# A change to a kernel

A Trainium2 kernel in raw Bass. Each change is traced through the code before it is run; then its result is given, and at the end why.

## The inputs

The reference program's inputs, by name, type and shape:

~~~text
x: float32 [128, 32, 256]
ctx_1024: float32 [128, 257, 256]
L0_xattn_Wq: float32 [256, 256]
L0_xattn_bq: float32 [256]
L0_xattn_Wk: float32 [256, 256]
L0_xattn_bk: float32 [256]
L0_xattn_Wv: float32 [256, 256]
L0_xattn_bv: float32 [256]
L0_xattn_Wo: float32 [256, 256]
L0_xattn_bo: float32 [256]
L0_attn_q_w: float32 [256, 256]
L0_attn_q_b: float32 [256]
L0_attn_k_w: float32 [256, 256]
L0_attn_k_b: float32 [256]
L0_attn_v_w: float32 [256, 256]
L0_attn_v_b: float32 [256]
L0_attn_o_w: float32 [256, 256]
L0_attn_o_b: float32 [256]
L0_attn_qn_scale: float32 [256]
L0_attn_kn_scale: float32 [256]
L0_ffn_gate_w: float32 [256, 8]
L0_ffn_gate_b: float32 [8]
L0_ffn_w1: float32 [8, 256, 1024]
L0_ffn_b1: float32 [8, 1024]
L0_ffn_w2: float32 [8, 1024, 256]
L0_ffn_b2: float32 [8, 256]
~~~

## The kernel

This version passes the check below. Parts that the changes do not touch are left out, as marked.

~~~python
from contextlib import ExitStack
import numpy as np
import concourse.bass as bass
from concourse import mybir
F32 = mybir.dt.float32
F32R = mybir.dt.float32r
BF16 = mybir.dt.bfloat16
I32 = mybir.dt.int32
ALU = mybir.AluOpType
ACT = mybir.ActivationFunctionType
AX = mybir.AxisListType
P = 128
B, L, D = 128, 32, 256
# ... lines 14 to 16 left out
C = D // P
TB = P // L
T = B * L // P
# ... lines 20 to 57 left out
HI, LO = 0, 1
# ... lines 59 to 62 left out
def build(nc, a, out):
    ctx = ExitStack()
    with ctx:
        def sb(name, shape, dt=F32):
            return ctx.enter_context(nc.sbuf_tensor(name, shape, dt))
# ... lines 68 to 72 left out
        wq, wk, wv, wo, av, ao = (sb(n, [P, C, D]) for n in ("wq", "wk", "wv", "wo", "av", "ao"))
        aqk = sb("aqk", [P, C, 2 * D])
        gw = sb("gw", [P, C, E])
        const = sb("const", [P, NCONST])
        wk_p, wv_p, av_p = (sb(n, [P, 2, C, D], F32R) for n in ("wk_p", "wv_p", "av_p"))
        b_qz = sb("b_qz", [P, C, 2])
        aqk_p = sb("aqk_p", [P, 2, C, 2 * D], F32R)
# ... lines 80 to 82 left out
        qn, kn = sb("qn", [P, C]), sb("kn", [P, C])
# ... lines 84 to 89 left out
        vlast = sb("vlast", [P, T, C, TB])
# ... lines 91 to 93 left out
        qz = sb("qz", [P, 2, C, TB, 2, L])
        nmx, esum, rsum = sb("nmx", [P, MT]), sb("esum", [P, MT]), sb("rsum", [P, MT])
        prob = sb("prob", [P, MT, S])
# ... lines 97 to 103 stand in the diff
        qbd2 = sb("qbd2", [P, C, HH, P])
        v2a = sb("v2a", [P, H, HD + 1])
        th, tabs, sneg = (sb(n, [P, 2 * D]) for n in ("th", "tabs", "sneg"))
# ... lines 107 to 141 left out
        spare_c = spare.rearrange("p (c n) -> p c n", c=C)
        counts = gather[:, 0, 0, 0:E]
        sh_heads = shared[:, 0:H * (HD + 1)].rearrange("p (h d) -> p h d", d=HD + 1)
        names = """const_in wq_in wkv_in weights_in bf_consts scaled zeroed last_in nlast_done bk_done vlast_done last_ps
# ... lines 146 to 152 stand in the diff
            slot_step slot_done sent slots_init slots_zero away_done top_done
            th_done relu_done tabs_done sneg_exp
            y_in0 y_in1 x_in0 x_in1 w1_in0 w1_in1 w2_in0 w2_in1 ffb_in ffb_ps ffb_done wk_in wv_in dt_ps dt_evac h_ps hid_done eo_ps eo_done et_ps fin_done fin_out0 fin_out1
            wparts_hi wparts_done ctx_hi ctx_parts y1T_hi y1T_parts
# ... lines 157 to 160 left out
        def settle(eng):
            eng.sem_inc(s["settled"], 1)
# ... lines 163 to 167 left out
        def tiles(body):
            for i in range(T + 2):
                body(i, i % 2)
        def stages(i):
            return i <= T - 2, i <= T - 1, 1 <= i <= T, 2 <= i
# ... lines 173 to 176 left out
        def once(t, n=0):
            return t == n
        def norms_ahead(i):
            return i <= T - 3
        @block.sync
        def _(sp):
            def load_ctx(t, r):
                sp.wait_ge(s["ctx_parts"], floor0(TB * t + 2 * r - 2))
                b = TB * t + 2 * r
# ... lines 186 to 200 left out
            def load_weights():
                for dst, src in ((qn, "qn"), (kn, "kn")):
                    sp.dma_start(dst[:, :], a[src].rearrange("(c p) -> p c", c=C),
                                 allow_slow_non_contiguous=True).then_inc(s["weights_in"], 16)
                for dst, src in ((aqk[:, :, 0:D], "q_w"), (aqk[:, :, D:2 * D], "k_w"), (av[:], "v_w"), (wo[:], "Wo"),
                                 (ao[:], "o_w"), (gw[:], "gate_w")):
                    sp.dma_start(dst, a[src].rearrange("(c p) n -> p c n", c=C)).then_inc(s["weights_in"], 16)
                for dst, src in ((r_o[:, :], "bo"), (r_v2[:, :], "v_b"), (r_o2[:, :], "o_b"),
                                 (r_qk[:, 0:D], "q_b"), (r_qk[:, D:2 * D], "k_b"), (r_g[:, :], "gate_b")):
                    sp.dma_start(dst, a[src].partition_broadcast(P)).then_inc(s["weights_in"], 16)
# ... lines 211 to 217 left out
            def body(i, half):
                q, xa, s1, s2 = stages(i)
# ... lines 220 to 231 left out
                if s1 and xa:
                    sp.wait_ge(s["x1_done"], i)
# ... lines 234 to 247 left out
                if s2:
                    sp.wait_ge(s["x2_done"], i - 1)
                    sp.dma_start(out[bass.ds(P * (i - 2), P), :], row[:, D:2 * D]).then_inc(s["x2_out"], 16)
            tiles(body)
            sp.wait_ge(s["sent"], 16 * T)
# ... lines 253 to 275 left out
            sp.wait_ge(s["x2_out"], 16 * T)
        @block.tensor
        def _(pe):
            mm = nc.tensor.matmul
            def last_rows():
                pe.wait_ge(s["wv_in"], 16)
                pe.wait_ge(s["last_in"], 16)
                for c in range(C):
                    for n in range(C):
                        last = mm(sh_c[:, c], wv[:, n, c * P:(c + 1) * P], lastT[:, n, :], start=n == 0, stop=n == C - 1)
                last.then_inc(s["last_ps"], 1)
# ... lines 287 to 297 left out
            def keys(t, j):
                b, g = TB * t + j, j % 2
                pe.wait_ge(s["ctx_parts"], b + 1)
                pe.wait_ge(s["k_evac"], b)
                for c in range(C):
                    for n in range(C):
                        for x, y in PASSES:
                            last = mm(kps[:, c, :], wk_p[:, x, n, c * P:(c + 1) * P], ctx_p[:, g, y, n, :],
                                      start=(n, x) == (0, LO), stop=(n, y) == (C - 1, LO))
                last.then_inc(s["k_done"], 1)
            def values(t, j, aside=None):
                b, g = TB * t + j, j % 2
                pe.wait_ge(s["v_evac"], b)
                if aside is not None:
                    self_ready(aside)
                for c in range(C):
                    for n in range(C):
                        for at, (x, y) in enumerate(PASSES):
                            last = mm(vps[:, c, :], ctx_p[:, g, x, n, c * P:(c + 1) * P], wv_p[:, y, n, :],
                                      start=(n, x) == (0, LO), stop=(n, y) == (C - 1, LO))
                            if (n, at) == (C - 1, len(PASSES) - 1) and c == C - 1:
                                last.then_inc(s["v_done"], 1)
                            if aside is not None:
                                self_head((c * C + n) * len(PASSES) + at)
            def scores(t, j, half):
                b = TB * t + j
                pe.wait_ge(s["qT_done"], t + 1)
                if b == 0:
                    pe.wait_ge(s["bk_done"], 1)
                pe.wait_ge(s["k_evac"], b + 1)
# ... lines 328 to 334 stand in the diff
                        last = mm(score[64 * e:64 * e + 64, m, 0:S],
                                  qz[rows, half, e, j, :, :].rearrange("p h q -> p (h q)"),
                                  kT[rows, b_slot(j), e, :], start=True, stop=True)
# ... lines 338 to 341 left out
            def transpose_probs(t, j):
                b = TB * t + j
# ... lines 344 to 351 left out
            def weighted_values(t, j):
                b = TB * t + j
                pe.wait_ge(s["v_evac"], b + 1)
                if j == 0:
                    pe.wait_ge(s["ext_step"], floor0(2 * t))
# ... lines 357 to 367 left out
            def project_out(x, w, ready, count, t, done):
                pe.wait_ge(s[ready], count)
                for c in range(C):
                    last = mm(shared[:, 0:D], x[:, c, :], w[:, c, :], start=c == 0, stop=c == C - 1)
                last.then_inc(s[done], 1)
            def transpose_rows(x, ready, t, done, to):
                pe.wait_ge(s[ready], t + 1)
                for c in range(C):
                    last = nc.tensor.transpose(to[:, c], x[:, c * P:(c + 1) * P], k["ident"])
                last.then_inc(s[done], 1)
            def project_qk(t):
                if once(t):
                    pe.wait_ge(s["wparts_done"], 5)
                pe.wait_ge(s["y1T_parts"], t + 1)
# ... lines 382 to 386 left out
            def project_v2(t):
                pe.wait_ge(s["y1T_parts"], t + 1)
                for c in range(C):
                    for x, y in PASSES:
                        last = mm(spare, y1T_p[:, x, c, :], av_p[:, y, c, :],
                                  start=(c, x) == (0, LO), stop=(c, y) == (C - 1, LO))
                last.then_inc(s["v2_ps"], 1)
# ... lines 394 to 411 left out
            def self_head(h):
                for j in range(TB):
# ... lines 414 to 423 left out
            def gate(t):
                pe.wait_ge(s["y2T_done"], t + 1)
                for c in range(C):
                    last = mm(shared[:, 0:E], y2T[:, c, :], gw[:, c, :], start=c == 0, stop=c == C - 1)
                last.then_inc(s["g_ps"], 1)
            def positions(t):
                pe.wait_ge(s["oh_done"], t + 1)
                pe.wait_ge(s["seen_done"], t + 1)
                pe.wait_ge(s["ext_step"], min(2 * t + 6, 2 * T))
                pe.wait_ge(s["bf_consts"], 2)
                mm(counts, tri_bf[:, :], oh[:, :], start=True, stop=False)
                mm(counts, ones_bf[:, :], seen[:, :], start=False, stop=True).then_inc(s["cum_ps"], 1)
            reader = ["const_in", 16]
            def turn(sem_name, count):
                pe.wait_ge(s[reader[0]], reader[1])
                reader[:] = sem_name, count
            def spare_free(xa, t, j):
                if xa:
                    pe.wait_ge(s["exp_done"], 2 * (TB * t + j) + 1)
            turn("xnT_done", 1)
            transpose_queries(0)
            turn("qT_done", 1)
# ... lines 446 to 451 left out
            def body(i, half):
                q, xa, s1, s2 = stages(i)
                t1, t2 = i - 1, i - 2
# ... lines 455 to 466 stand in the diff
                    (2, 2): s2 and (lambda: (turn("x2_step", 3 * t2 + 1), project_out(att2, ao, "att2_done", t2 + 1, t2, "o2_ps"))),
# ... lines 468 to 475 stand in the diff
                        between[j, place]()
                for j in range(TB):
                    ahead = xa and (j < TB - 1 or q)
                    ta, ja = (i, j + 1) if j < TB - 1 else (i + 1, 0)
                    if xa:
# ... lines 481 to 485 left out
                    if ahead:
                        values(ta, ja, t2 if j == 1 and s2 else None)
                    short(j, 2)
                    if xa:
                        transpose_probs(i, j)
                    short(j, 3)
                    if xa:
# ... lines 493 to 500 left out
            positions(T - 1)
# ... lines 502 to 504 left out
            turn("dt_evac", 0)
# ... lines 506 to 558 left out
        def _(act):
            af = nc.scalar.activation
# ... lines 561 to 568 left out
            def copy_rows(dst, src, ready, t, done):
                act.wait_ge(s[ready], t + 1)
                af(dst, src, ACT.Copy).then_inc(s[done], 1)
            def even_heads(dst, src, ready, count, done):
                act.wait_ge(s[ready], count)
                af(dst[:, :, :], src, ACT.Copy, scale=k["even"]).then_inc(s[done], 1)
            def queries(t, half):
                act.wait_ge(s["q_ps"], t + 1)
                act.wait_ge(s["s_done"], floor0(2 * TB * (t - 1)))
                for c in range(C):
                    for h, heads in ((0, "even"), (1, "odd")):
                        last = af(qz[:, half, c, :, h, :], sh_c[:, c].rearrange("p (j q) -> p j q", j=TB), ACT.Identity,
                                  bias=b_qz[:, c, h:h + 1], scale=k[heads])
                last.then_inc(s["qT_done"], 1)
            def exps(t, j):
                b = TB * t + j
                for c in range(C):
                    act.wait_ge(s["max_done"], 2 * b + c + 1)
                    for g in range(2):
                        m = 2 * c + g
                        last = af(prob[:, m, :], score[:, m, 0:S], ACT.Exp, bias=nmx[:, m:m + 1], scale=1.0,
                                  accum_out=esum[:, m:m + 1])
                    last.then_inc(s["exp_done"], 1)
            def keys(t, j):
                b = TB * t + j
                act.wait_ge(s["k_done"], b + 1)
                act.wait_ge(s["s_done"], floor0(2 * (b - 1)))
                for c in range(C):
                    last = af(kT[:, j % 2, c, 0:SM], kps[:, c, :], ACT.Identity, bias=b_k[:, c:c + 1], scale=1.0)
                last.then_inc(s["k_evac"], 1)
            def context_hi(t, j):
                b, r, g = TB * t + j, j // 2, j % 2
                act.wait_ge(ctx_in[r], 16 * C * (t + 1))
                act.wait_ge(s["v_done"], floor0(b - 1))
                for c in range(C):
                    last = af(ctx_p[:, g, HI, c, :], ctxT[:, r, c, g, 0:SM], ACT.Identity, bias=nlast[:, c, b:b + 1], scale=1.0)
                last.then_inc(s["ctx_hi"], 1)
            def values(t, j):
                b = TB * t + j
                act.wait_ge(s["v_done"], b + 1)
                act.wait_ge(s["pv_done"], floor0(b - 1))
                af(vv[:, j % 2], vps[:, :, :], ACT.Copy).then_inc(s["v_evac"], 1)
            def probsT(t, j):
                b = TB * t + j
                if j == 2:
                    act.wait_ge(s["pt_done"], 2 * b + 1)
# ... lines 615 to 620 stand in the diff
                af(sq[:, :], y1[:, :], ACT.Square, scale=float(1 / np.sqrt(D)), accum_out=msq[:, 0:1]).then_inc(s["sq_done"], 1)
            def sigmoid_tanh(t):
                act.wait_ge(s["s2_ps"], t + 1)
                act.wait_ge(s["pv2_ps"], t)
                af(th[:, :], shared[:, :], ACT.Tanh, scale=float(SCALE / 2)).then_inc(s["th_done"], 1)
                af(sneg[:, :], shared[:, :], ACT.Relu, scale=-1.0).then_inc(s["relu_done"], 1)
            def sigmoid_abs(t):
                act.wait_ge(s["th_done"], t + 1)
                af(tabs[:, :], th[:, :], ACT.Abs).then_inc(s["tabs_done"], 1)
            def sigmoid_exp(t):
                act.wait_ge(s["relu_done"], t + 1)
                af(sneg[:, :], sneg[:, :], ACT.Exp, scale=float(-SCALE)).then_inc(s["sneg_exp"], 1)
            def gate_exp(t):
                act.wait_ge(s["logit_done"], t + 1)
                act.wait_ge(s["route_step"], floor0(5 * t))
                af(ex[:, :], logit[:, :], ACT.Exp, bias=nlm[:, 0:1], scale=1.0, accum_out=se[:, 0:1]).then_inc(s["ex_done"], 1)
            def weight_hi(part, full):
                af(part, full, ACT.Copy).then_inc(s["wparts_hi"], 1)
            act.wait_ge(s["wk_in"], 16 * 4)
            weight_hi(wk_p[:, HI], wk[:, :, :])
            copy_rows(xnT[:, :, :], sh_c, "qt_ps", 0, "xnT_done")
# ... lines 642 to 644 left out
            weight_hi(wv_p[:, HI], wv[:, :, :])
# ... lines 646 to 651 left out
            def body(i, half):
                q, xa, s1, s2 = stages(i)
                t1, t2 = i - 1, i - 2
                for j in range(TB):
                    ahead = xa and (j < TB - 1 or q)
                    ta, ja = (i, j + 1) if j < TB - 1 else (i + 1, 0)
                    if j == 3 and once(i):
                        act.wait_ge(s["scaled"], 2 * C)
                        weight_hi(aqk_p[:, HI, 0], aqk[:, 0, :])
                        weight_hi(aqk_p[:, HI, 1], aqk[:, 1, :])
# ... lines 662 to 673 stand in the diff
                        sigmoid_tanh(t2)
                    if j == 2 and s2:
                        act.wait_ge(s["o2_ps"], t2)
                        copy_rows(att2[:, :, :], spare_c, "at2_ps", t2, "att2_done")
                    if j == 1 and s1:
                        squares(t1)
                    if j == 3 and s2:
                        copy_rows(y2T[:, :, :], sh_c, "y2t_ps", t2, "y2T_done")
                    if ahead:
                        values(ta, ja)
                    if j == 0 and s2:
# ... lines 685 to 692 stand in the diff
                        copy_rows(xnT[:, :, :], sh_c, "qt_ps", i + 1, "xnT_done")
                    if j == 2 and s1:
# ... lines 695 to 700 stand in the diff
            af(ffb[:, :], kps[:, 0, 0:E * (FT + C)], ACT.Copy).then_inc(s["ffb_done"], 1)
            act.wait_ge(s["ffb_done"], 1)
            def hidden(e):
                act.wait_ge(s["eo_ps"], e)
                for f in range(FT):
                    if f % 3 == 0:
                        act.wait_ge(s["h_ps"], 3 * e + f // 3 + 1)
                    af(hid[:, f, :], hps[f // 3][:, f % 3, :], ACT.Gelu_apprx_tanh,
                       bias=b1[:, bass.ds(e, 1), f:f + 1].rearrange("p a b -> p (a b)"), scale=1.0).then_inc(s["hid_done"], 1)
            hidden(0)
            for e in range(1, E):
                hidden(e)
# ... lines 713 to 730 stand in the diff
                settle(dve)
                v.bn_aggr(mv[n][:, :], stat[n][:, :]).then_inc(s[step], 1)
                dve.wait_ge(s[step], base + 2)
            def norm_x(t):
                dve.wait_ge(s["xq_in"], 16 * (t + 1))
                norm_stats(xq[:, :], "q", "xn_stat", 3 * t)
                dve.wait_ge(s["xn_pow"], t)
                v.tensor_scalar(ve["q"][:, :], mv["q"][:, 1:2], 1e-5, None, ALU.add).then_inc(s["xn_stat"], 1)
            def norm_x_apply(t):
                dve.wait_ge(s["xn_pow"], t + 1)
                dve.wait_ge(s["qt_ps"], t)
                v.tensor_scalar(xn[:, :], xq[:, :], mv["q"][:, 0:1], rstd["q"][:, 0:1], ALU.subtract, ALU.mult
                                ).then_inc(s["xn_done"], 1)
            def weight_lo(lo, full, hi, count):
                dve.wait_ge(s["wparts_hi"], count)
                v.tensor_tensor(lo, full, hi.bitcast(F32), ALU.subtract).then_inc(s["wparts_done"], 1)
            def context_lo(t, j):
                b, r, g = TB * t + j, j // 2, j % 2
                dve.wait_ge(s["ctx_hi"], b + 1)
                for c in range(C):
                    last = v.scalar_tensor_tensor(ctx_p[:, g, LO, c, :], ctxT[:, r, c, g, 0:SM], nlast[:, c, b:b + 1],
                                                  ctx_p[:, g, HI, c, :].bitcast(F32), ALU.add, ALU.subtract)
                last.then_inc(s["ctx_parts"], 1)
            def maxima(t, j):
                b = TB * t + j
                for c in range(C):
                    dve.wait_ge(s["s_done"], 2 * b + c + 1)
                    v.tensor_reduce(nmx[:, 2 * c:2 * c + 2], score[:, 2 * c:2 * c + 2, 0:S], AX.X, ALU.max, negate=True
                                    ).then_inc(s["max_done"], 1)
            def normalise(t, j):
                b = TB * t + j
                for c in range(C):
# ... lines 763 to 765 left out
                    for g in range(2):
                        m = 2 * c + g
                        last = v.tensor_scalar(prob[:, m, 0:SM], prob[:, m, 0:SM], rsum[:, m:m + 1], None, ALU.mult)
                    last.then_inc(s["norm_done"], 1)
            def probsT(t, j):
                b = TB * t + j
                dve.wait_ge(s["pt_done"], 2 * b + 1)
                v.tensor_copy(probT[:, 0, :, :].rearrange("p n x -> p (n x)"), score[:, 0, :]).then_inc(s["pta_evac"], 1)
            def extract(t):
                dve.wait_ge(s["pv_done"], TB * (t + 1))
                dve.wait_ge(s["o1_ps"], t)
                if once(t):
                    dve.wait_ge(s["vlast_done"], C)
                v.scalar_tensor_tensor(att[:, :, :].rearrange("p c (j q) -> p c j q", j=TB),
                                       gather[:, :, 0, :].rearrange("p c (j q) -> p c j q", j=TB), k["even"],
                                       vlast[:, t, :, :].unsqueeze(3).to_broadcast([P, C, TB, L]), ALU.mult, ALU.add
                                       ).then_inc(s["ext_step"], 1)
                dve.wait_ge(s["ext_step"], 2 * t + 1)
                v.scalar_tensor_tensor(att[:, :, :], gather[:, :, 1, :], k["odd"], att[:, :, :], ALU.mult, ALU.add
                                       ).then_inc(s["ext_step"], 1)
            def last_values():
                dve.wait_ge(s["last_ps"], 1)
                for c in range(C):
                    v.tensor_scalar(vlast[:, :, c, :], sh_c[:, c].rearrange("p (t j) -> p t j", j=TB), b_v[:, c:c + 1], None,
                                    ALU.add).then_inc(s["vlast_done"], 1)
            def residual1(t):
                dve.wait_ge(s["o1_ps"], t + 1)
                dve.wait_ge(s["xrb_done"], t + 1)
                dve.wait_ge(s["x1b_done"], t)
                v.tensor_tensor(x1[:, :], shared[:, 0:D], xr[:, :], ALU.add).then_inc(s["x1_step"], 1)
            def residual1_stats(t):
                dve.wait_ge(s["x1_step"], 3 * t + 1)
                v.bn_stats(stat["1"][:, :], x1[:, :]).then_inc(s["x1_step"], 1)
            def residual1_mean(t):
                dve.wait_ge(s["x1_step"], 3 * t + 2)
                settle(dve)
                v.bn_aggr(mv["1"][:, :], stat["1"][:, :]).then_inc(s["x1_step"], 1)
                dve.wait_ge(s["x1_step"], 3 * t + 3)
                v.tensor_scalar(ve["1"][:, :], mv["1"][:, 1:2], 1e-5, None, ALU.add).then_inc(s["x1_done"], 1)
            def norm1(t):
# ... lines 806 to 811 stand in the diff
                v.scalar_tensor_tensor(qk[:, :], shared[:, :], rrms[:, 0:1], r_qk[:, :], ALU.mult, ALU.add
                                       ).then_inc(s["qk_done"], 1)
                dve.wait_ge(s["qk_done"], t + 1)
                v.tensor_tensor(qkc[:, :].rearrange("p (h d) -> p h d", d=HD), qk[:, :].rearrange("p (h d) -> p h d", d=HD),
                                k["cos"].unsqueeze(1).to_broadcast([P, 2 * H, HD]), ALU.mult).then_inc(s["qkc_done"], 1)
                v.tensor_tensor(pairs(qks)[:, :, :, 1], pairs(qk)[:, :, :, 0], sines(1), ALU.mult).then_inc(s["qks_odd"], 1)
            def rope_add(t):
                dve.wait_ge(s["qkc_done"], t + 1)
                dve.wait_ge(s["qks_done"], t + 1)
                dve.wait_ge(s["qks_odd"], t + 1)
                v.tensor_tensor(qk[:, :], qkc[:, :], qks[:, :], ALU.add).then_inc(s["rope_done"], 1)
            def evac_v2(t):
                dve.wait_ge(s["v2_ps"], t + 1)
                v.tensor_tensor(v2a[:, :, 0:HD], spare.rearrange("p (h d) -> p h d", d=HD),
                                r_v2[:, :].rearrange("p (h d) -> p h d", d=HD), ALU.add).then_inc(s["v2_done"], 1)
            def sigmoid_product(t):
                dve.wait_ge(s["sneg_exp"], t + 1)
                dve.wait_ge(s["tabs_done"], t + 1)
                v.scalar_tensor_tensor(th[:, :], tabs[:, :], 1.0, sneg[:, :], ALU.add, ALU.mult).then_inc(s["sig_flat"], 1)
            def inverse2(t):
                dve.wait_ge(s["pv2_ps"], t + 1)
                v.tensor_scalar(ssum[:, :], sh_heads[:, :, HD], 2e-8, None, ALU.add).then_inc(s["ssum_step"], 1)
                dve.wait_ge(s["ssum_step"], 2 * t + 1)
                v.reciprocal(rsum2[:, :], ssum[:, :]).then_inc(s["ssum_step"], 1)
            def weigh2(t):
                dve.wait_ge(s["ssum_step"], 2 * t + 2)
                dve.wait_ge(s["at2_ps"], t)
                v.tensor_tensor(att2n[:, :].rearrange("p (h d) -> p h d", d=HD), sh_heads[:, :, 0:HD],
                                rsum2[:, :].unsqueeze(2).to_broadcast([P, H, HD]), ALU.mult).then_inc(s["att2n_done"], 1)
            def residual2(t):
                dve.wait_ge(s["o2_ps"], t + 1)
                if once(t):
                    dve.wait_ge(s["slots_zero"], 16 * (E * CAP // P))
                dve.wait_ge(s["sent"], 16 * t)
                dve.wait_ge(s["x2_out"], 16 * t)
                v.tensor_tensor(row[:, D:2 * D], shared[:, 0:D], x1b[:, :], ALU.add).then_inc(s["x2_step"], 1)
            def residual2_stats(t):
                dve.wait_ge(s["x2_step"], 3 * t + 1)
                v.bn_stats(stat["2"][:, :], row[:, D:2 * D]).then_inc(s["x2_step"], 1)
            def residual2_mean(t):
                dve.wait_ge(s["x2_step"], 3 * t + 2)
                settle(dve)
                v.bn_aggr(mv["2"][:, :], stat["2"][:, :]).then_inc(s["x2_step"], 1)
                dve.wait_ge(s["x2_step"], 3 * t + 3)
                v.tensor_scalar(ve["2"][:, :], mv["2"][:, 1:2], 1e-5, None, ALU.add).then_inc(s["x2_done"], 1)
            def norm2(t):
                dve.wait_ge(s["x2_pow"], t + 1)
                v.tensor_scalar(row[:, 0:D], row[:, D:2 * D], mv["2"][:, 0:1], rstd["2"][:, 0:1], ALU.subtract, ALU.mult
                                ).then_inc(s["y2_done"], 1)
            def logits(t):
                dve.wait_ge(s["g_ps"], t + 1)
                v.tensor_tensor(logit[:, :], shared[:, 0:E], r_g[:, :], ALU.add).then_inc(s["route_step"], 1)
                dve.wait_ge(s["route_step"], 5 * t + 1)
                v.tensor_reduce(nlm[:, :], logit[:, :], AX.X, ALU.max, negate=True).then_inc(s["logit_done"], 1)
            def choose(t):
# ... lines 867 to 869 left out
                v.tensor_scalar(pr[:, :], ex[:, :], rse[:, 0:1], None, ALU.mult).then_inc(s["route_step"], 1)
# ... lines 871 to 873 left out
                v.scalar_tensor_tensor(eqr[:, :], pr[:, :], row[:, 2 * D:2 * D + 1], k["rank"], ALU.is_equal, ALU.mult
# ... lines 875 to 880 left out
            def position(t):
                dve.wait_ge(s["cum_ps"], t + 1)
                dve.wait_ge(s["oh_done"], t + 1)
                v.tensor_tensor(cumoh[:, :], counts, oh[:, :], ALU.mult).then_inc(s["cum_read"], 1)
                v.tensor_tensor(seen[:, :], seen[:, :], oh[:, :], ALU.add).then_inc(s["seen_done"], 1)
                dve.wait_ge(s["cum_read"], t + 1)
                v.tensor_reduce(pos[:, :], cumoh[:, :], AX.X, ALU.add).then_inc(s["pos_done"], 1)
            v.memset(qbd2[:], 0.0).then_inc(s["zeroed"], 1)
            norm_x(0)
            norm_x_apply(0)
# ... lines 891 to 894 left out
            v.tensor_scalar(nlast[:, :, :], lastT[:, :, :], -1.0, None, ALU.mult).then_inc(s["nlast_done"], 1)
            dve.wait_ge(s["wk_in"], 16 * 4)
            weight_lo(wk_p[:, LO], wk[:, :, :], wk_p[:, HI], 1)
            context_lo(0, 0)
            dve.wait_ge(s["bq_in"], 16 * 4)
            for h, heads in ((0, "even"), (1, "odd")):
                v.tensor_scalar(b_qz[:, :, h], b_q[:, :], k[heads], None, ALU.mult).then_inc(s["bq_done"], 1)
            dve.wait_ge(s["wv_in"], 16)
            weight_lo(wv_p[:, LO], wv[:, :, :], wv_p[:, HI], 2)
# ... lines 904 to 908 left out
            context_lo(0, 1)
            dve.wait_ge(s["wkv_in"], 16 * 5)
            v.tensor_copy(kT[:, :, :, SM:S], b_k[:, :].unsqueeze(1).unsqueeze(3).to_broadcast([P, 2, C, 1])
                          ).then_inc(s["bk_done"], 1)
# ... lines 913 to 971 stand in the diff
            def dispatched(e):
                dve.wait_ge(s["dt_ps"], e + 1)
                dve.wait_ge(s["h_ps"], floor0(3 * e))
                v.tensor_copy(disp[:, :, :].rearrange("p c n -> p (c n)"), dps).then_inc(s["dt_evac"], 1)
            def expert(i, r, after=True):
# ... lines 977 to 987 left out
                v.scalar_tensor_tensor(fa[:, r, :], kps[:, 0, :], x_a[:, r, D:D + 1], x_a[:, r, 0:D],
                                       ALU.mult, ALU.add)
                v.scalar_tensor_tensor(fb[:, r, :], vps[0:CR, 0, :], x_b[:, r, D:D + 1], x_b[:, r, 0:D],
                                       ALU.mult, ALU.add).then_inc(s["fin_done"], 1)
# ... lines 992 to 1002 left out
        @block.gpsimd
        def _(pool):
            g = nc.gpsimd
# ... lines 1006 to 1019 stand in the diff
            def rms(t):
                pool.wait_ge(s["sq_done"], t + 1)
                settle(pool)
                g.tensor_scalar(mse[:, :], msq[:, :], 1e-8, None, ALU.add).then_inc(s["rms_step"], 1)
                pool.wait_ge(s["rms_step"], t + 1)
                g.tensor_tensor(rrms[:, :], mse[:, :], k["mhalf"], ALU.pow).then_inc(s["rrms_done"], 1)
            def rope_sin(t):
                pool.wait_ge(s["qk_done"], t + 1)
                g.tensor_tensor(pairs(qks)[:, :, :, 0], pairs(qk)[:, :, :, 1], sines(0), ALU.mult).then_inc(s["qks_done"], 1)
            def residual_bias2(t):
                pool.wait_ge(s["y1_done"], t + 1)
                pool.wait_ge(s["x2_step"], floor0(3 * (t - 1) + 1))
                g.tensor_tensor(x1b[:, :], x1[:, :], r_o2[:, :], ALU.add).then_inc(s["x1b_done"], 1)
            def slot_numbers(t):
                pool.wait_ge(s["top_done"], t + 1)
                settle(pool)
                g.tensor_scalar(first[:, :], top[:, :], -float(CAP), float(E * CAP - 1), ALU.mult, ALU.add
# ... lines 1037 to 1040 left out
                settle(pool)
# ... lines 1042 to 1044 left out
                g.tensor_tensor(off[:, :], slot[:, :], away[:, :], ALU.subtract).then_inc(s["slot_step"], 1)
                pool.wait_ge(s["slot_step"], 7 * t + 5)
                settle(pool)
                g.tensor_scalar(kept[:, :], pos[:, :], float(CAP), off[:, 0:1], ALU.is_le, ALU.mult).then_inc(s["slot_step"], 1)
# ... lines 1049 to 1052 left out
                settle(pool)
# ... lines 1054 to 1057 left out
            def send(t):
                if once(t):
                    pool.wait_ge(s["slots_zero"], 16 * (E * CAP // P))
                pool.wait_ge(s["y2_done"], t + 1)
                settle(pool)
                g.indirect_dma_start(out=slots, out_offset=bass.IndirectOffsetOnAxis(sloti[:, 0:1], 0), in_=row[:, :],
                                     in_offset=None, bounds_check=E * CAP - 1, oob_is_err=False).then_inc(s["sent"], 16)
            pool.wait_ge(s["const_in"], 16)
            g.tensor_copy(away[:, :], k["token"]).then_inc(s["away_done"], 1)
            power("q", "xn_stat", 3, 0, "xn_pow")
# ... lines 1068 to 1095 stand in the diff
            for i in range(0, E // 2):
                for r in range(2):
                    pool.wait_ge(s["fin_done"], 2 * i + r + 1)
                    settle(pool)
# ... lines 1100 to 1104 left out
def kernel(x, ctx_1024, L0_xattn_Wq, L0_xattn_bq, L0_xattn_Wk, L0_xattn_bk, L0_xattn_Wv, L0_xattn_bv, L0_xattn_Wo,
# ... lines 1106 to 1111 left out
    arrays = {
        "x": np.asarray(x).reshape(B * L, D), "ctxT": ctxT, "lastT": ctxT[:, :, S - 1], "const": constants(),
        "Wq": np.asarray(L0_xattn_Wq).T, "Wk": np.asarray(L0_xattn_Wk).T, "Wv": np.asarray(L0_xattn_Wv).T,
        "Wo": np.asarray(L0_xattn_Wo).T, "q_w": np.asarray(L0_attn_q_w).T, "k_w": np.asarray(L0_attn_k_w).T,
        "v_w": np.asarray(L0_attn_v_w).T, "o_w": np.asarray(L0_attn_o_w).T,
        "bq": L0_xattn_bq, "bk": L0_xattn_bk, "bv": L0_xattn_bv, "bo": L0_xattn_bo,
        "q_b": L0_attn_q_b, "k_b": L0_attn_k_b, "v_b": L0_attn_v_b, "o_b": L0_attn_o_b,
        "qn": L0_attn_qn_scale, "kn": L0_attn_kn_scale, "gate_w": L0_ffn_gate_w, "gate_b": L0_ffn_gate_b,
# ... lines 1120 to 1129 left out
~~~

## The check

Each version is built for the chip and then run in the instruction-level simulator with its race detector on. The run must end, and the outputs must be finite and agree with the reference within bounds. A version can fail by a data race, a semaphore race, a deadlock, NaN or inf, wrong values, a read of memory that it has not written, or a refusal by the build. The simulator fills memory that was never written with NaN and refuses most reads of bytes that still belong to an earlier tile.

## Change 1, to the kernel above

~~~diff
--- before.py
+++ after.py
@@ -97,7 +97,6 @@
         probT = sb("probT", [P, C, 2, HH * L])
         att = sb("att", [P, C, P])
         xr, x1, x1b, y1, sq = (sb(n, [P, D]) for n in ("xr", "x1", "x1b", "y1", "sq"))
-        y1T = sb("y1T", [P, C, P])
         y1T_p = sb("y1T_p", [P, 2, C, P], F32R)
         qk, qkc, qks = sb("qk", [P, 2 * D]), sb("qkc", [P, 2 * D]), sb("qks", [P, 2 * D])
         qkT = sb("qkT", [P, 2 * C, P])
@@ -146,7 +145,7 @@
             xq_in bq_in xr_in xn_stat xn_pow xn_done qt_ps xnT_done q_ps qT_done bq_done
             k_done k_evac v_done v_evac s_done max_done exp_done rsum_done norm_done
             pt_done pta_evac ptb_evac pv_done ext_step
-            xrb_done o1_ps x1_step x1_done x1_pow y1_done sq_done rms_step rrms_done x1b_done y1t_ps y1T_done
+            xrb_done o1_ps x1_step x1_done x1_pow y1_done sq_done rms_step rrms_done x1b_done y1t_ps
             qk_ps qk_done qkc_done qks_done qks_odd rope_done v2_ps v2_done qkt_ps qkT_done qbd2_in s2_ps sig_flat
             pv2_ps ssum_step att2n_done at2_ps att2_done o2_ps x2_step x2_done x2_pow y2_done x2_out
             y2t_ps y2T_done g_ps route_step logit_done ex_done oh_done cum_ps pos_step cum_read seen_done pos_done
@@ -328,7 +327,7 @@
                 if j == 0 and t >= 2:
                     pe.wait_ge(s["v2_done"], t - 1)
                 if j == 2 and t >= 1:
-                    pe.wait_ge(s["y1T_done"], t)
+                    pe.wait_ge(s["y1T_parts"], t)
                 for e in range(C):
                     for m in range(MT):
                         rows = slice(32 * m, 32 * m + 32)
@@ -455,12 +454,12 @@
                 t3 = (t2 - 1) if i >= 3 else None
                 between = {
                     (0, 0): s2 and (lambda: (turn("relu_done", t2 + 1), scores2(t2))),
-                    (0, 1): t3 is not None and (lambda: positions(t3)),
-                    (0, 2): (s1 and (lambda: (turn("x1_step", 3 * t1 + 1),
-                                              project_out(att, wo, "ext_step", 2 * t1 + 2, t1, "o1_ps")))
-                             or once(i) and (lambda: (turn("vlast_done", C), last_rows()))),
+                    (0, 2): lambda: (t3 is not None and positions(t3),
+                                     s1 and (turn("x1_step", 3 * t1 + 1),
+                                             project_out(att, wo, "ext_step", 2 * t1 + 2, t1, "o1_ps")),
+                                     once(i) and (turn("vlast_done", C), last_rows())),
                     (0, 3): q and (lambda: (turn("xnT_done", i + 2), transpose_queries(i + 1))),
-                    (1, 1): s1 and (lambda: (spare_free(xa, i, 1), transpose_rows(y1, "y1_done", t1, "y1t_ps", spare_c))),
+                    (1, 2): s1 and (lambda: (spare_free(xa, i, 1), transpose_rows(y1, "y1_done", t1, "y1t_ps", spare_c))),
                     (1, 3): s2 and (lambda: self_values(t2, xa)),
                     (2, 0): s1 and (lambda: (turn("qk_done", t1 + 1), project_qk(t1))),
                     (2, 1): s2 and (lambda: (spare_free(xa, i, 2), transpose_rows(att2n, "att2n_done", t2, "at2_ps", spare_c))),
@@ -468,8 +467,8 @@
                     (2, 3): s1 and (lambda: (turn("qkT_done", t1 + 1), transpose_qk(t1))),
                     (3, 0): q and (lambda: (turn("qT_done", i + 2), project_queries(i + 1))),
                     (3, 1): s2 and (lambda: (turn("y2T_done", t2 + 1), transpose_rows(row, "y2_done", t2, "y2t_ps", sh_c))),
-                    (3, 2): s2 and (lambda: (turn("logit_done", t2 + 1), gate(t2))),
-                    (3, 3): s1 and (lambda: (spare_free(xa, i, 3), project_v2(t1))),
+                    (3, 3): lambda: (s2 and (turn("logit_done", t2 + 1), gate(t2)),
+                                     s1 and (spare_free(xa, i, 3), project_v2(t1))),
                 }
                 def short(j, place):
                     if between.get((j, place)):
@@ -615,6 +614,10 @@
                     af(probT[:, 0, :, :].rearrange("p n x -> p (n x)"), score[:, 0, :], ACT.Copy).then_inc(s["pta_evac"], 1)
                 act.wait_ge(s["pt_done"], 2 * b + 2)
                 af(probT[:, 1, :, :].rearrange("p n x -> p (n x)"), score[:, 2, :], ACT.Copy).then_inc(s["ptb_evac"], 1)
+            def rows_hi(t):
+                act.wait_ge(s["y1t_ps"], t + 1)
+                act.wait_ge(s["v2_ps"], t)
+                af(y1T_p[:, HI], spare_c, ACT.Copy).then_inc(s["y1T_hi"], 1)
             def squares(t):
                 act.wait_ge(s["y1_done"], t + 1)
                 act.wait_ge(s["rms_step"], t)
@@ -662,12 +665,14 @@
                         weight_hi(av_p[:, HI], av[:, :, :])
                     if xa and (j < 2 or q):
                         context_hi(*((i, j + 2) if j < 2 else (i + 1, j - 2)))
+                    if j == 0 and i >= 3:
+                        gate_exp(t2 - 1)
                     if j == 3 and q:
                         queries(i + 1, 1 - half)
                     if xa:
                         exps(i, j)
                     if j == 1 and s1:
-                        copy_rows(y1T[:, :, :], spare_c, "y1t_ps", t1, "y1T_done")
+                        rows_hi(t1)
                     if ahead:
                         keys(ta, ja)
                     if j == 0 and s2:
@@ -685,8 +690,6 @@
                         sigmoid_abs(t2)
                     if xa:
                         probsT(i, j)
-                    if j == 3 and s2:
-                        gate_exp(t2)
                     if j == 0 and s2:
                         sigmoid_exp(t2)
                     if j == 0 and q:
@@ -695,6 +698,7 @@
                         act.wait_ge(s["qbd2_in"], 16 * HH * t1)
                         copy_rows(qkT[:, :, :].rearrange("p c n -> p (c n)"), shared[:, :], "qkt_ps", t1, "qkT_done")
             tiles(body)
+            gate_exp(T - 1)
             hps = [score[:, m, 0:3 * CAP].rearrange("p (f n) -> p f n", f=3) for m in range(3)]
             af(gelu_table[:, :], k["ones"][:, 0:1], ACT.Gelu_apprx_tanh)
             act.wait_ge(s["ffb_ps"], 1)
@@ -713,18 +717,16 @@
         @block.vector
         def _(dve):
             v = nc.vector
-            def setup(j):
-                if j == 2:
-                    dve.wait_ge(s["weights_in"], 16 * 14)
-                    for c in range(C):
-                        v.tensor_scalar(aqk[:, c, 0:D], aqk[:, c, 0:D], qn[:, c:c + 1], None, ALU.mult
-                                        ).then_inc(s["scaled"], 1)
-                        v.tensor_scalar(aqk[:, c, D:2 * D], aqk[:, c, D:2 * D], kn[:, c:c + 1], None, ALU.mult
-                                        ).then_inc(s["scaled"], 1)
-                if j == 3:
-                    for c in range(C):
-                        weight_lo(aqk_p[:, LO, c], aqk[:, c, :], aqk_p[:, HI, c], 3 + c)
-                    weight_lo(av_p[:, LO], av[:, :, :], av_p[:, HI], 5)
+            def setup_scales():
+                dve.wait_ge(s["weights_in"], 16 * 14)
+                for c in range(C):
+                    v.tensor_scalar(aqk[:, c, 0:D], aqk[:, c, 0:D], qn[:, c:c + 1], None, ALU.mult).then_inc(s["scaled"], 1)
+                    v.tensor_scalar(aqk[:, c, D:2 * D], aqk[:, c, D:2 * D], kn[:, c:c + 1], None, ALU.mult
+                                    ).then_inc(s["scaled"], 1)
+            def setup_parts():
+                for c in range(C):
+                    weight_lo(aqk_p[:, LO, c], aqk[:, c, :], aqk_p[:, HI, c], 3 + c)
+                weight_lo(av_p[:, LO], av[:, :, :], av_p[:, HI], 5)
             def norm_stats(x, n, step, base):
                 v.bn_stats(stat[n][:, :], x).then_inc(s[step], 1)
                 dve.wait_ge(s[step], base + 1)
@@ -806,6 +808,9 @@
                 dve.wait_ge(s["x1_pow"], t + 1)
                 v.tensor_scalar(y1[:, :], x1[:, :], mv["1"][:, 0:1], rstd["1"][:, 0:1], ALU.subtract, ALU.mult
                                 ).then_inc(s["y1_done"], 1)
+            def rows_lo(t):
+                dve.wait_ge(s["y1T_hi"], t + 1)
+                v.tensor_tensor(y1T_p[:, LO], spare_c, y1T_p[:, HI].bitcast(F32), ALU.subtract).then_inc(s["y1T_parts"], 1)
             def evac_qk(t):
                 dve.wait_ge(s["qk_ps"], t + 1)
                 dve.wait_ge(s["rrms_done"], t + 1)
@@ -913,59 +918,80 @@
             def body(i, half):
                 q, xa, s1, s2 = stages(i)
                 t1, t2 = i - 1, i - 2
-                for j in range(TB):
-                    if xa:
-                        maxima(i, j)
-                    if j == 1 and s1:
-                        norm1(t1)
-                    if xa and (j < 2 or q):
-                        context_lo(*((i, j + 2) if j < 2 else (i + 1, j - 2)))
-                    if j == 0 and s1:
-                        extract(t1)
-                    if j == 0 and once(i):
-                        norm_x(1)
-                    if j == 2 and s1:
-                        evac_qk(t1)
-                    if xa:
-                        normalise(i, j)
-                    if j == 0 and i >= 3:
-                        position(t2 - 1)
-                    if j == 0 and q:
-                        norm_x_apply(i + 1)
-                    if j == 3 and s2:
-                        logits(t2)
-                    if j == 0 and s1:
-                        residual1(t1)
-                    if j == 2 and s1:
-                        rope_add(t1)
-                    if j == 2 and s2:
-                        residual2(t2)
-                    if xa and j != 2:
-                        probsT(i, j)
-                    if j == 3 and s1:
-                        evac_v2(t1)
-                    if j == 3 and s2:
-                        choose(t2)
-                    if j == 3 and norms_ahead(i):
-                        norm_x(i + 2)
-                    if j == 0 and s1:
-                        residual1_stats(t1)
-                        residual1_mean(t1)
-                    if j == 0 and s2:
-                        sigmoid_product(t2)
-                    if j == 1 and s2:
-                        inverse2(t2)
-                        weigh2(t2)
-                    if j == 2 and s2:
-                        residual2_stats(t2)
-                    if j == 2 and s2:
-                        residual2_mean(t2)
-                        norm2(t2)
-                    if once(i):
-                        setup(j)
-                    if j == 0 and once(i):
-                        last_values()
+                if xa:
+                    maxima(i, 0)
+                    context_lo(i, 2)
+                if i >= 3:
+                    choose(t2 - 1)
+                if s1:
+                    extract(t1)
+                if once(i):
+                    norm_x(1)
+                if xa:
+                    normalise(i, 0)
+                if q:
+                    norm_x_apply(i + 1)
+                if i >= 3:
+                    position(t2 - 1)
+                if s1:
+                    residual1(t1)
+                if xa:
+                    probsT(i, 0)
+                if s1:
+                    residual1_stats(t1)
+                    residual1_mean(t1)
+                if once(i):
+                    last_values()
+                if s2:
+                    sigmoid_product(t2)
+                if s1:
+                    norm1(t1)
+                if xa:
+                    maxima(i, 1)
+                    context_lo(i, 3)
+                if norms_ahead(i):
+                    norm_x(i + 2)
+                if xa:
+                    normalise(i, 1)
+                if s1:
+                    rows_lo(t1)
+                if xa:
+                    probsT(i, 1)
+                if s2:
+                    inverse2(t2)
+                    weigh2(t2)
+                if xa:
+                    maxima(i, 2)
+                if s1:
+                    evac_qk(t1)
+                if q:
+                    context_lo(i + 1, 0)
+                if xa:
+                    normalise(i, 2)
+                if s1:
+                    rope_add(t1)
+                if s2:
+                    residual2(t2)
+                    residual2_stats(t2)
+                    residual2_mean(t2)
+                    norm2(t2)
+                if once(i):
+                    setup_scales()
+                if xa:
+                    maxima(i, 3)
+                if q:
+                    context_lo(i + 1, 1)
+                if xa:
+                    normalise(i, 3)
+                    probsT(i, 3)
+                if s2:
+                    logits(t2)
+                if s1:
+                    evac_v2(t1)
+                if once(i):
+                    setup_parts()
             tiles(body)
+            choose(T - 1)
             position(T - 1)
             dps = shared[:, 0:C * CAP]
             ops_ = score[:, 3, 0:C * CAP].rearrange("p (c n) -> p c n", c=C)
@@ -1006,14 +1032,6 @@
             def power(n, ready, count, t, done):
                 pool.wait_ge(s[ready], count)
                 g.tensor_tensor(rstd[n][:, :], ve[n][:, :], k["mhalf"], ALU.pow).then_inc(s[done], 1)
-            def rows_parts(t):
-                pool.wait_ge(s["y1T_done"], t + 1)
-                pool.wait_ge(s["v2_ps"], t)
-                settle(pool)
-                g.tensor_copy(y1T_p[:, HI], y1T[:, :, :]).then_inc(s["y1T_hi"], 1)
-                pool.wait_ge(s["y1T_hi"], t + 1)
-                g.tensor_tensor(y1T_p[:, LO], y1T[:, :, :], y1T_p[:, HI].bitcast(F32), ALU.subtract
-                                ).then_inc(s["y1T_parts"], 1)
             def residual_bias(t):
                 pool.wait_ge(s["xr_in"], 16 * (t + 1))
                 g.tensor_tensor(xr[:, :], xr[:, :], r_o[:, :], ALU.add).then_inc(s["xrb_done"], 1)
@@ -1068,28 +1086,23 @@
             def body(i, half):
                 q, xa, s1, s2 = stages(i)
                 t1, t2 = i - 1, i - 2
-                for j in range(TB):
-                    if j == 0 and once(i):
-                        power("q", "xn_stat", 6, 1, "xn_pow")
-                    if j == 0 and s1:
-                        residual_bias(t1)
-                    if j == 2 and s1:
-                        rope_sin(t1)
-                    if j == 1 and s1:
-                        rows_parts(t1)
-                    if j == 1 and s1:
-                        rms(t1)
-                    if j == 0 and s1:
-                        power("1", "x1_done", t1 + 1, t1, "x1_pow")
-                    if j == 0 and i >= 3:
-                        slot_numbers(t2 - 1)
-                        send(t2 - 1)
-                    if j == 2 and s2:
-                        power("2", "x2_done", t2 + 1, t2, "x2_pow")
-                    if j == 3 and norms_ahead(i):
-                        power("q", "xn_stat", 3 * (i + 3), i + 2, "xn_pow")
-                    if j == 3 and s1:
-                        residual_bias2(t1)
+                if once(i):
+                    power("q", "xn_stat", 6, 1, "xn_pow")
+                if s1:
+                    residual_bias(t1)
+                    power("1", "x1_done", t1 + 1, t1, "x1_pow")
+                if i >= 3:
+                    slot_numbers(t2 - 1)
+                    send(t2 - 1)
+                if s1:
+                    rms(t1)
+                if norms_ahead(i):
+                    power("q", "xn_stat", 3 * (i + 3), i + 2, "xn_pow")
+                if s1:
+                    residual_bias2(t1)
+                    rope_sin(t1)
+                if s2:
+                    power("2", "x2_done", t2 + 1, t2, "x2_pow")
             tiles(body)
             slot_numbers(T - 1)
             send(T - 1)
~~~

### Trace

1. The hunks, in order.
 - SBUF tensor `y1T` goes, and so does semaphore `y1T_done`.
 - PE `scores` at j == 2 waits on `y1T_parts` instead of `y1T_done`.
 - PE `between`: `positions` moves from (0,1) to (0,2), the transpose of `y1` from (1,1) to (1,2), and `gate` from (3,2) to (3,3).
 - ACT gains `rows_hi` (`spare_c` to `y1T_p[:, HI]`, `y1T_hi`). `gate_exp` moves to j == 0 of the next trip, with one after the loop.
 - DVE: `setup` is split. `rows_lo` is new (`spare_c`, `y1T_p`, `y1T_parts`). The body is a flat list, with `choose` one trip later and `norm_x(i + 2)` and `norm1` earlier.
 - Pool: `rows_parts` goes, and the body becomes a flat list in a new order.

2. Operands of the new pair. `af(y1T_p[:, HI], spare_c, ACT.Copy)` reads PSUM and writes SBUF F32R of shape [P, C, P]. `rows_lo` reads one PSUM tensor and one SBUF tensor. The Trainium skill's PSUM page allows both engines to read PSUM and a VectorE instruction at most one PSUM tensor input. HI is written under that name before LO reads it, because `rows_lo` waits on `y1T_hi` >= t + 1. Both are legal.

3. Can PE overwrite `spare` while ACT or DVE reads it? ACT waits on `y1t_ps`. DVE waits on `y1T_hi`, so the two reads are ordered. `scores(i, 2)` waits on `y1T_parts` >= i, which is t1 + 1. On trip T, without scores, `project_qk(t1)` at (2,0) waits on `y1T_parts` >= t1 + 1 before the `att2n` transpose at (2,1) writes `spare`. That closes the read side. Overwriting `y1T_p` is held by `act.wait_ge(s["v2_ps"], t)`; project_qk of the earlier tile precedes that project_v2 on PE, and matmuls complete in program order.

4. Does the PE move create a cycle with ACT at j = 1? ACT `rows_hi` stands before ACT `keys(i, 2)`. PE reaches (1,2) after `values(i, 2)`. PE `keys(i, 2)` needs `k_evac` >= 4i + 2 and `values(i, 2)` needs `v_evac` >= 4i + 2; both come from ACT's j = 0 evacuations of block (i, 1). `ctx_parts` >= 4i + 3 comes from `context_lo(i, 2)` in DVE's first group. `y1_done` comes from `norm1`, before DVE's `maxima(i, 1)`. No cycle on the printed lines.

5. `gate_exp` and `choose`. Trip 2 runs `logits(0)`, which raises `route_step` to 1. On trip 3 ACT's `gate_exp(0)` needs `logit_done` >= 1 and `route_step` >= 0, and DVE's `choose(0)` follows. `positions(0)` then needs `oh_done` >= 1 and `ext_step` >= 6, which `extract(2)` supplies. On trip T + 1 `choose(T - 2)` runs, then `logits(T - 1)`, and the tails do tile T - 1 on ACT and DVE. The counts agree. `choose` writes row column 2D after `residual2(t)` has waited on `sent` >= 16t, so the earlier send has finished with `row`.

6. `norm_x(i + 2)` now runs in DVE's second group. It needs `xq_in` >= 16(i + 3) and `xn_pow` >= i + 2. The power for tile i + 1 was issued on trip i - 1, or by the `once` line on trip 0. `norm_x_apply(i + 1)` precedes it, so `xq` can be reloaded. The SP load itself stands in omitted lines, so its place relative to the other SP waits is undecided here.

7. The Pool order. The old body issued `rope_sin(t1)` at j == 2 and `residual_bias2(t1)` at j == 3. The new one is:
 - `rms(t1)`
 - `power("q", ...)`
 - `residual_bias2(t1)`
 - `rope_sin(t1)`
 - `power("2", ...)`

 `residual_bias2` holds `pool.wait_ge(s["x2_step"], floor0(3 * (t - 1) + 1))`. Which DVE instruction supplies that count?

8. Trip 1: t1 = 0, and the count is floor0(-2). Taking floor0 as a clamp at 0, as its name and uses indicate, the wait passes at once. `rope_sin(0)` follows, and `rope_add(0)` gets `qks_done` = 1. This trip passes.

9. Trip 2: t1 = 1, t2 = 0. Pool `residual_bias2(1)` needs `x2_step` >= 1. The increments printed for `x2_step` are in `residual2`, `residual2_stats` and `residual2_mean`, three per tile, and the first `residual2` call is `residual2(0)` on this trip. `x2_step` is therefore 0 when Pool arrives. DVE's third group is:
 - `evac_qk(1)`
 - `context_lo(3, 0)`
 - `normalise(2, 2)`
 - `rope_add(1)`
 - `residual2(0)`

 `rope_add(1)` holds `dve.wait_ge(s["qks_done"], t + 1)`, a wait for 2.

10. `qks_done` is incremented only by `rope_sin`, which is on Pool; DVE's odd half increments `qks_odd`. After trip 1 it is 1, and the second increment is in `rope_sin(1)`, queued behind `residual_bias2(1)`. Pool waits for DVE's `residual2(0)`, and DVE waits in front of it for Pool's `rope_sin(1)`. Each engine's sequencer takes its own stream in order, so neither side can pass its wait. Could another `x2_step` increment free Pool? None is reachable before `rope_add(1)`.

11. Does trip 2 exist, and is it reached? T = B * L / P = 128 * 32 / 128 = 32, so it is an ordinary trip with both s1 and s2 true. The old order had `rope_sin(1)` ahead of that wait, so `rope_add(1)` and then `residual2(0)` could proceed. In a middle trip i the same pair would appear: `x2_step` >= 3(i - 2) + 1 against `qks_done` >= i.

12. Weighing. The new `spare` reads, the `y1T_p` writes and the moved gate chain close on their waits. The cycle between Pool's `residual_bias2(1)` and DVE's `rope_add(1)` does not depend on timing and is met on trip 2, before any output check. The forecast is a hang in the third pass of the loop body.

Verdict before the run: it deadlocks (chance of passing: 3 in 100).

### Result

The version deadlocked.

~~~text
DeadlockException: Deadlock detected!
simulate(): machine quiescent with 11 timeline(s) still parked — deadlock:
  Core 0: DVE waits for PL, PL waits for DVE.
  Core 0: DVE is stuck at I-18393 (EventSemaphore, just before kernel.py:827): qks_done (Sem151) is 1 and must be >= 2. PL I-23417 (TensorTensor, kernel.py:1046) would add 1, but comes 1 instruction after I-23415, where PL is stuck; 30 more instructions would add to it.
  Core 0: PL is stuck at I-23415 (TensorTensor, kernel.py:1050): x2_step (Sem167) is 0 and must be >= 1. DVE I-18399 (TensorTensor, kernel.py:852) would add 1, but comes 4 instructions after I-18393, where DVE is stuck; 95 more instructions would add to it.
  Core 0: PE is stuck at I-1762 (EventSemaphore, just before kernel.py:396): x2_step (Sem167) is 0 and must be >= 1. DVE I-18399 (TensorTensor, kernel.py:852) would add 1, but comes 4 instructions after I-18393, where DVE is stuck; 95 more instructions would add to it.
  Core 0: ACT is stuck at I-14655 (Activation, kernel.py:570): qkt_ps (Sem156) is
~~~

## Trying a fix

Steps 9 and 10 found this fault. DVE's `qks_done` 1 against 2 is `rope_add(1)`; Pool's `x2_step` 0 against 1 is `residual_bias2(1)`. The repair must issue `rope_sin` before that wait; moving `residual2` ahead of `rope_add` would disturb DVE's order instead.

~~~diff
--- before.py
+++ after.py
@@ -1100,6 +1100,6 @@
                     power("q", "xn_stat", 3 * (i + 3), i + 2, "xn_pow")
                 if s1:
+                    rope_sin(t1)
                     residual_bias2(t1)
-                    rope_sin(t1)
                 if s2:
                     power("2", "x2_done", t2 + 1, t2, "x2_pow")
~~~

`rope_sin(1)` needs only `qk_done` from `evac_qk(1)`, which stands before `rope_add(1)`. Then `residual2(0)` frees `residual_bias2(1)`, and `power("2", ...)` still precedes the need of `norm2(0)`. No semaphore count or buffer changes. PE's parked wait on `x2_step` clears with them. The remaining risk is a race or cycle from trip 3 on, where `gate_exp`, `choose` and `positions` first run in their new places; their printed waits close, so passing is likely. Chance of passing: 86 in 100.

The patched version passed the check.

The run confirms that exchanging the two calls removes the deadlock, and that no later trip or tail fails the check; the patched version was not run on a chip. The patch cures the fault and adds no wait. It gives up only the new relative order of `residual_bias2` and `rope_sin`. Another place is DVE's body, with `residual2(t2)` ahead of `rope_add(t1)`; no run tested that.

## Why change 1 failed

The deciding rule comes from the code and the message: a wait must not stand ahead of an increment that its own producer needs first. Before the change, `rope_sin` stood at j == 2 and `residual_bias2` at j == 3, so the Pool increment came first. A chip would hang as well, since the waits are real semaphore waits in each engine's own stream; not run.

The trace in hindsight. The forecast was right, and by the real cause. Steps 9 and 10 decided it. The 95 further increments after the first agree with three per tile over 32 tiles, as steps 9 and 11 counted. Step 6 left the `xq` load open because its SP lines are omitted, and step 8 took `floor0` as a clamp at 0 from its name and uses; trip 1 did pass. The patched version keeps the `spare`, `y1T_parts`, gate and `norm_x` changes, so in the simulator those moves hold together.

To carry over. When the instructions of one engine's loop body are reordered, take each moved wait and list what its producer engine must pass before the increment. Check that none of those waits is fed, directly or through the waits of a third engine, by an instruction now queued behind the moved one, from the first trip on which both stages are active.
